# A change to a kernel

A Trainium2 kernel in raw Bass. Each change is traced through the code before it is run; then its result is given, and at the end why.

## The inputs

The reference program's inputs, by name, type and shape:

~~~text
x: float32 [8, 128, 512]
ctx_4096: float32 [8, 128, 512]
fside_Bx32xSxS2_0: float32 [8, 32, 128, 128]
mask_BxSxS2_bk0: bool [8, 128, 128]
L0_attn_up_w: float32 [128, 512]
L0_attn_gate_w: float32 [128, 512]
L0_attn_local_point: float32 [128]
L0_attn_local_approx_output: float32 [512, 128]
L0_attn_fuse_weight: float32 [512, 128, 6]
L0_attn_discount_factor: float32 [6]
L0_attn_ffn_gate_w: float32 [1248, 512]
L0_attn_ffn_up_w: float32 [1248, 512]
L0_attn_ffn_down_w: float32 [512, 1248]
L0_xattn_Wq: float32 [512, 4096]
L0_xattn_Wk: float32 [512, 4096]
L0_xattn_Wv: float32 [512, 4096]
L0_xattn_Wo: float32 [4096, 512]
L0_ffn_W_org: float32 [512, 512]
L0_ffn_lora_down: float32 [8, 512, 64]
L0_ffn_lora_up: float32 [8, 64, 512]
L0_ffn_lora_keys: float32 [8, 128]
L0_ffn_Wq: float32 [128, 512]
L1_attn_qkv_w: float32 [12288, 512]
L1_attn_out_w: float32 [512, 4096]
L1_attn_gate_w: float32 [4096, 512]
L1_attn_norm_w: float32 [4096]
L1_xattn_Wq: float32 [512, 512]
L1_xattn_Wk: float32 [512, 128]
L1_xattn_Wv: float32 [512, 128]
L1_xattn_Wo: float32 [512, 512]
L1_ffn_weight_q3: int8 [8192, 12]
L1_ffn_weight_norm: float32 [8192, 1]
L1_ffn_bias: float32 [512]
~~~

## The kernel

This version passes the check below. Parts that the changes do not touch are left out, as marked.

~~~python
import numpy as np
import concourse.bass as bass
from concourse import mybir
from contextlib import ExitStack
FP32 = mybir.dt.float32
F32R = mybir.dt.float32r
I32 = mybir.dt.int32
U8 = mybir.dt.uint8
ACT = mybir.ActivationFunctionType
ALU = mybir.AluOpType
AX = mybir.AxisListType
P = 128
B, S, D = 8, 128, 512
T = B * S
KC = D // P
HALF = T // 2
HB = B // 2
NSLOT, PIECE = 5, 1024
TAYLOR = 7
FG = 5
FPAD = FG * 256
HG = 16
E, R = 8, 64
KVH, GQ, HD = 8, 4, 16
EPS = 1e-5
MASKED = 1e30
PJ_PER = dict(ln=B, taylor=4, ffn=FG * 8, l0x=HG * 16, l0f=2 * B, l1a=HG * 20, l1xv=4, l1f=4)
PJ_ORDER = ["ln0", "taylor", "ffn", "l0x", "l0f", "l1a", "l1xv", "ln4", "l1f", "ln5"]
OU_PER = dict(taylor=B, ffn=FG * B, l0x=HG * B, l0f=B, l1a=HG * B, l1x=B, l1f=B)
OU_ORDER = ["taylor", "ffn", "l0x", "l0f", "l1a", "l1x", "l1f"]
CONSTS_IN = ["identity", "local_point", "discount", "bias", "lora_keys", "lora_wq", "expert_rows", "norm_w",
             "one", "block_mask", "q3", "q3_norm"]
FFN_STEPS = [("F", 0), ("F", 1), ("O", 0), ("F", 2), ("O", 1), ("F", 3), ("O", 2), ("O", 3)]
# ... lines 34 to 38 left out
def halves(engine, groups, half, tail=True):
    last = groups - 1
    half((0, 0), None)
    with engine.Fori(0, last) as i:
        half((i, 1), (i, 0))
        half((i + 1, 0), (i, 1))
    half((last, 1), (last, 0))
    if tail:
        half(None, (last, 1))
def starts(order, per):
    at, out = 0, {}
    for name in order:
        out[name] = at
        at += per["ln" if name[:2] == "ln" else name]
    return out
PJ = starts(PJ_ORDER, PJ_PER)
HI = starts(PJ_ORDER, {k: v if k in ("ln", "l1f") else 0 for k, v in PJ_PER.items()})
OU = starts(OU_ORDER, OU_PER)
SC = dict(l0x=0, l1a=HG * B, l1x=2 * HG * B)
PV = dict(l0x=0, l1a=HG * B)
KG = 4
NG = B * KVH // KG
LNV = [0, 1, 3, 5, 7, 8]
LT = [None, 0, B, 2 * B]
SLOT = dict(
# ... lines 64 to 73 left out
def build(nc, a):
    ctx = ExitStack()
    with ctx:
        def sb(name, shape, dt=FP32):
            return ctx.enter_context(nc.sbuf_tensor(name, shape, dt))
        def psum(name):
            return ctx.enter_context(nc.psum_tensor(name, [P, 512], FP32))
        def sem(name):
            return ctx.enter_context(nc.semaphore(name))
        RAW = sb("raw", [P, NSLOT, PIECE])
        WH = sb("w_hi", [P, NSLOT, PIECE], F32R)
        WL = sb("w_lo", [P, NSLOT, PIECE], F32R)
        X = sb("x", [P, B, D])
        XTH = sb("xt_hi", [P, KC, T], F32R)
        XTL = sb("xt_lo", [P, KC, T], F32R)
        with ExitStack() as shared:
            KW = shared.enter_context(nc.sbuf_tensor("keys_whole", [P, 2, T], FP32))
        CH = sb("ctx_hi", [P, KC, T], F32R)
        CL = sb("ctx_lo", [P, KC, T], F32R)
        NA = 4096
        with ExitStack() as shared:
            QK = shared.enter_context(nc.sbuf_tensor("queries_keys", [P, 4, 512], FP32))
            VT = shared.enter_context(nc.sbuf_tensor("values", [P, HB, 256], FP32))
            TA = shared.enter_context(nc.sbuf_tensor("probs_turned", [P, 2, 256], FP32))
        with ExitStack() as shared:
            AF = shared.enter_context(nc.sbuf_tensor("act_whole", [P, 3072], FP32))
        AH = sb("act_hi", [P, NA], F32R)
        with ExitStack() as shared:
            SQ = shared.enter_context(nc.sbuf_tensor("sumsq", [P, B, 256], FP32))
            G = shared.enter_context(nc.sbuf_tensor("gate", [P, 2, 512], FP32))
        with ExitStack() as shared:
            TW = shared.enter_context(nc.sbuf_tensor("turned_whole", [P, KG, 512], FP32))
        AL = sb("act_lo", [P, NA], F32R)
        with ExitStack() as shared:
            FS = shared.enter_context(nc.sbuf_tensor("side", [P, 2, HB, 2, S], FP32))
        KX = sb("keys_blocked", [P, 8, 2 * S])
        with ExitStack() as shared:
            M = shared.enter_context(nc.sbuf_tensor("mask_bias", [P, B, S], FP32))
            MI = shared.enter_context(nc.sbuf_tensor("mask_int", [P, B, S // 4], I32))
        with ExitStack() as shared:
            Y = shared.enter_context(nc.sbuf_tensor("y", [P, B, D], FP32))
        VP = sb("values_padded", [P, 2, PIECE])
        W3 = sb("w3", [P, 2 * PIECE])
        W8 = sb("w3_bytes", [P, 2 * PIECE], U8)
        PR = sb("probs", [P, 4, 512])
        DT = sb("decay", [P, 256])
        IDN = sb("identity", [P, P])
        BIAS = sb("bias", [P, D])
        Q3 = sb("q3_packed", [P, 4, 16 * 3], I32)
        QN = sb("q3_norm", [P, 4, 16])
        QT = sb("q3_tmp", [P, 4, 64], I32)
        QU = sb("q3_tmp2", [P, 4, 64], I32)
        QN2 = sb("q3_norm2", [P, 64])
        ST = sb("bn_stats", [P, B, 6])
        MV = sb("bn_mean_var", [P, B, 2])
        VE = sb("var_eps", [P, B])
        SD = sb("std", [P, B])
        RS = sb("rstd", [P, B])
        LP = sb("local_point", [P, 1])
        DC = sb("discount", [P, 6])
        CE = sb("coef_exp", [P, 6])
        MX = sb("row_max", [P, 4, 4])
        NM = sb("neg_max", [P, 4, 4])
        SU = sb("row_sum", [P, 4, 2])
        SM = sb("row_sum_min", [P, 2])
        RC = sb("row_recip", [P, 4 * GQ])
        SUMS = sb("row_sums", [P, 4 * GQ])
        KEYS = sb("lora_keys", [P, E])
        with ExitStack() as shared:
            QI = shared.enter_context(nc.sbuf_tensor("q3_int", [P, 4, 64, 3], I32))
        LQ = sb("lora_wq", [P, KC, P])
        SEL = sb("expert_rows", [E, KC, P])
        XM = sb("x_sum", [P, KC, B])
        LQT = sb("lora_q", [P, B])
        LS = sb("lora_exp", [B, E])
        LSM = sb("lora_stats", [B, 4])
        LCO = sb("lora_coef", [B, E])
        LCT = sb("lora_coef_t", [E, B])
        LCR = sb("lora_coef_rows", [P, KC, B])
        NW = sb("norm_w", [P, 2 * HG])
        ONE = sb("one", [P, 1])
        BM = sb("block_mask", [P, 2])
        SS = sb("mean_sq", [P, B])
        SSD = sb("mean_sq_std", [P, B])
        YR = sb("y_scale", [P, B])
# ... lines 159 to 192 left out
        kr_full, kr_out, kx_ready, q_full, q_out = (sem(n) for n in ("kr_full", "kr_out", "kx_ready", "q_full", "q_out"))
        gs_full, lx_nm, lx_exp, lx_sum, lx_rc, lx_pn, tn_full, tn_out, pg_full, lx_on = (sem(n) for n in
            ("gs_full", "lx_nm", "lx_exp", "lx_sum", "lx_rc", "lx_pn", "tn_full", "tn_out", "pg_full", "lx_on"))
        dq, w_deq, bias_added = sem("dq"), sem("w_deq"), sem("bias_added")
        def f32(ap):
            return ap.bitcast(FP32)
        def wslot(t, s, cols):
            return t[:, s, :].rearrange("p (c n) -> p c n", n=cols)
        def wpair(t, slots, c, cols):
            return wslot(t, slots[c // 2], cols)[:, c % 2, :]
        def heads_of(which, h, j):
            return QK[:, 2 * which + h, j * S:(j + 1) * S]
        def tile_b(t):
            return t[:, 3584:3840]
        def grp(t, m):
            return t[:, m * 512:(m + 1) * 512]
        V1 = 4 * HALF
        ON1 = V1 + B * P
        def pads(b):
            return VP[:, b % 2, 0:2 * P]
        BASE_SLOTS, DOWN_SLOTS, UP_SLOTS = (2, 3), (4, 0), (1, 2)
        WQ_SLOTS, WO_SLOTS, L1F_SLOTS = (1, 2), (4, 3), (1, 2)
        FSF = FS[:, :, :, :, :].rearrange("p a b h s -> p (a b h s)")
        TY = [FSF[:, n * 512:(n + 1) * 512] for n in range(4)]
        MF = M[:, :, :].rearrange("p b s -> p (b s)")
        GT = [FSF[:, 0:256], FSF[:, 256:512]]
        SQT = [FSF[:, 512:768], FSF[:, 768:1024]]
        F = FSF[:, 1024:2048].rearrange("p (a n) -> p a n", a=2)
        HF = [MF[:, 0:512], MF[:, 512:1024]]
        SG = PR[:, 0, :]
        def part(t, j):
            return t[:, j // 2, (j % 2) * 256:(j % 2 + 1) * 256]
        def score(j):
            return sc[j // 2][:, (j % 2) * 256:(j % 2 + 1) * 256]
        def turned_probs(j):
            return tp[:, (j % 2) * 256:(j % 2 + 1) * 256]
        def nth(base, i, per, j):
            return i * per + (base + j), (base + j) % 2
# ... lines 231 to 235 left out
        CONSTS = [IDN[:], LP[:], DC[:], BIAS[:], KEYS[:], LQ[:], SEL[:], NW[:], ONE[:], BM[:], Q3[:], QN[:]]
        @block.sync
        def _(sp):
            def load(s, k, src):
                if not isinstance(k, int) or k > 0:
                    sp.wait_ge(w_ready[s], k)
                sp.dma_start(RAW[:, s, :], src).then_inc(w_in[s], 16)
            def load_ctx(c):
                if c >= 2:
                    sp.wait_ge(c_ready, c - 1)
                sp.dma_start(FSF[:, (c % 2) * T:(c % 2 + 1) * T], a["ctx_t"][c]).then_inc(c_in[c % 2], 16)
# ... lines 247 to 256 left out
            def load_l0x(i, n):
                s = L0X_SLOTS[n]
                src = a["l0x_w"][i, n] if isinstance(i, int) else a["l0x_w"][bass.ds(i, 1), n].rearrange("a p n -> (a p) n")
                load(s, i + SLOT["l0x"][s], src)
            def load_sides(i):
                for hf in range(2):
                    sp.wait_ge(sx_nm, i * B + (hf + 1) * HB)
                    src = a["side"][i, hf] if isinstance(i, int) else a["side"][bass.ds(i, 1), hf].rearrange("a p n -> (a p) n")
                    sp.dma_start(FS[:, hf].rearrange("p b h s -> p (b h s)"), src).then_inc(fs_in[hf], 16)
# ... lines 266 to 302 left out
        def _(pool):
            def hold(*waits):
                for s, v in waits:
                    pool.wait_ge(s, v)
                pool.sem_inc(passed, 1)
            def split_lo(s, k):
                pool.wait_ge(w_hi[s], k + 1)
                pool.tensor_tensor(WL[:, s, :], RAW[:, s, :], f32(WH[:, s, :]), ALU.subtract).then_inc(w_ready[s], 1)
            def split(s, k, free=None):
                pool.wait_ge(w_in[s], k * 16 + 16)
                hold(*([free] if free else []))
                pool.tensor_tensor(WH[:, s, :], RAW[:, s, :], ONE[:].broadcast_to((P, PIECE)), ALU.mult).then_inc(w_hi[s], 1)
                pool.wait_ge(w_hi[s], k + 1)
                pool.tensor_tensor(WL[:, s, :], RAW[:, s, :], f32(WH[:, s, :]), ALU.subtract).then_inc(w_ready[s], 1)
            def split_ctx():
                for c in range(KC):
                    src = FSF[:, (c % 2) * T:(c % 2 + 1) * T]
                    pool.wait_ge(c_in[c % 2], 16 * (c // 2 + 1))
                    pool.tensor_tensor(CH[:, c, :], src, ONE[:].broadcast_to((P, T)), ALU.mult).then_inc(c_hi, 1)
                    pool.wait_ge(c_hi, c + 1)
                    pool.tensor_tensor(CL[:, c, :], src, f32(CH[:, c, :]), ALU.subtract).then_inc(c_ready, 1)
# ... lines 324 to 335 left out
            def add_masks(i):
                for hf in range(2):
                    pool.wait_ge(fs_in[hf], i * 16 + 16)
                    for h in range(2):
                        pool.tensor_tensor(FS[:, hf, :, h, :], FS[:, hf, :, h, :], M[:, hf * HB:(hf + 1) * HB, :],
                                           ALU.add).then_inc(fm_ready[hf], 1)
            pool.wait_ge(ln_x, 2 * B)
            split(0, SLOT["l0x"][0], (pj_full, PJ["l0x"]))
# ... lines 344 to 371 left out
            def both_heads(hf):
                at = slice(hf * HB, (hf + 1) * HB)
                pool.wait_ge(la_sqa, (HG - 1) * B + (hf + 1) * HB + 2)
                pool.tensor_tensor(SQ[:, at, 0:S], SQ[:, at, 0:S], SQ[:, at, S:2 * S], ALU.add).then_inc(la_ssq, 1)
            for s in (3, 0):
                split_lo(s, SLOT["l1x"][s])
# ... lines 378 to 382 left out
            def block_keys(n):
                b, part = n // 2, n % 2
                if n >= 2:
                    pool.wait_ge(gs_full, KG * (n - 1))
                pool.wait_ge(kr_out, 2 * (b // HB) + 2)
                pool.tensor_tensor(KX[:, n % 2, :].rearrange("p (j s) -> p j s", j=2),
                                   KW[:, part, b * S:(b + 1) * S].unsqueeze(1).broadcast_to((P, 2, S)),
                                   BM[:].unsqueeze(2).broadcast_to((P, 2, S)), ALU.mult).then_inc(kx_ready, 1)
            def pad_values(b):
                if b >= 2:
                    pool.wait_ge(pg_full, 2 * (b - 1))
                for part in range(2):
                    v = V1 + b * P + part * 64
                    dst = pads(b)[:, part * P:(part + 1) * P].rearrange("p (k w) -> p k w", w=2 * HD)
                    pool.tensor_tensor(dst[:, :, part * HD:(part + 1) * HD],
                                       AF[:, v:v + 64].rearrange("p (k w) -> p k w", w=HD),
                                       ONE[:].unsqueeze(2).broadcast_to((P, KG, HD)), ALU.mult).then_inc(pad_ready, 1)
            def normalise(n, g):
                pool.wait_ge(lx_rc, n * KG + g + 1)
                p = PR[:, g, :].rearrange("p (h s) -> p h s", h=GQ)
                pool.tensor_tensor(p, p, RC[:, g * GQ:(g + 1) * GQ].unsqueeze(2).broadcast_to((P, GQ, S)),
                                   ALU.mult).then_inc(lx_pn, 1)
# ... lines 405 to 422 left out
        def _(pe):
            def mm3(out, w, x, first=True, last=True):
                (wh, wl), (xh, xl) = w, x
                pe.matmul(out, wh, xh, start=first, stop=False)
                pe.matmul(out, wh, xl, start=False, stop=False)
                return pe.matmul(out, wl, xh, start=False, stop=last)
            def pj_free(n):
                if not isinstance(n, int) or n >= 2:
                    pe.wait_ge(pj_done, n - 1)
            def ou_free(n):
                if not isinstance(n, int) or n >= 2:
                    pe.wait_ge(x_done, n - 1)
            def layer_norm(l):
                turn(l, range(B))
            def turn(l, batches):
                for b in batches:
                    n = PJ[f"ln{l}"] + b
                    pe.wait_ge(ln_x, B * l + b + 1)
                    pj_free(n)
                    for c in range(KC):
                        last = pe.transpose(pj[n % 2][:, c * P:(c + 1) * P], PR[:, b % 2, c * P:(c + 1) * P], IDN[:])
                    last.then_inc(pj_full, 1)
            def turn_rows(l, batches):
                for b in batches:
                    pe.wait_ge(ln_x, B * l + b + 1)
                    if LT[l] + b >= 2:
                        pe.wait_ge(lt_done, LT[l] + b - 1)
                    for c in range(KC):
                        last = pe.transpose(sc[b % 2][:, c * P:(c + 1) * P], PR[:, 2 + b % 2, c * P:(c + 1) * P], IDN[:])
                    last.then_inc(lt_full, 1)
            def project(fill, w, x, width=512):
                n, bank = fill
                pj_free(n)
                for c in range(KC):
                    last = mm3(pj[bank][:, 0:width], w(c), x(c), c == 0, c == KC - 1)
                last.then_inc(pj_full, 1)
            def both(ts, f):
                return tuple(f(t) for t in ts)
            XT, C, W, A = (XTH, XTL), (CH, CL), (WH, WL), (AH, AL)
            def wide(x, hf):
                return lambda c: both(x, lambda t: t[:, c, hf * HALF:(hf + 1) * HALF])
            def rows(x, b):
                return lambda c: both(x, lambda t: t[:, c, b * S:(b + 1) * S])
            def wcols(s, j, cols=256, width=P):
                return lambda c: both(W, lambda t: wslot(t, s, cols)[:, c, j * width:(j + 1) * width])
            def wrows(s):
                return lambda c: both(W, lambda t: wpair(t, s, c, 512))
            def ready(s, k):
                pe.wait_ge(w_ready[s], k + 1)
# ... lines 472 to 492 left out
            def ffn_half(now, before):
                for kind, n in FFN_STEPS:
                    ffn_step(now, before, kind, n)
# ... lines 496 to 521 left out
            def l0x_half(now, before):
                for kind, n in L0X_STEPS:
                    l0x_step(now, before, kind, n)
                    if not before and kind == "F" and n in (1, 2):
                        turn_rows(1, (2 * n + 2, 2 * n + 3))
# ... lines 527 to 583 left out
            def l0x_tail(kind, n):
                l0x_step(None, (HG - 1, 1), kind, n)
            def base(b):
                n, bank = nth(PJ["l0f"], 0, 0, b)
                if b == 0:
                    for s in BASE_SLOTS:
                        ready(s, SLOT["l0f"][s])
                pe.wait_ge(lt_done, LT[2] + b + 1)
                pj_free(n)
                for c in range(KC):
                    last = mm3(pj[bank][:], rows(XT, b)(c), wrows(BASE_SLOTS)(c), c == 0, c == KC - 1)
                last.then_inc(pj_full, 1)
            def down(hf, e):
                if hf == 0 and e == 0:
                    for s in DOWN_SLOTS:
                        ready(s, SLOT["l0f"][s])
                w = lambda c: both(W, lambda t: wpair(t, DOWN_SLOTS, c, 512)[:, e * P:(e + 1) * P])
                project(nth(PJ["l0f"], 0, 0, B + hf * 4 + e), w, wide(XT, hf))
            def up(hf, b):
                if b == 0:
                    pe.wait_ge(lf_lo, 4 * hf + 4)
                    if hf == 0:
                        ready(1, SLOT["l0f"][1])
                        ready(2, SLOT["l0f_up"])
                n, bank = nth(OU["l0f"], 0, 0, hf * HB + b)
                ou_free(n)
                for e in range(KC):
                    last = mm3(ou[bank][:], both(A, lambda t: grp(t, 4 * hf + e)[:, b * S:(b + 1) * S]),
                               wcols(UP_SLOTS[e // 2], 0, 512, 512)(e % 2), e == 0, e == KC - 1)
                last.then_inc(ou_full, 1)
# ... lines 614 to 665 left out
            def l1a_half(now, before):
                for kind, n in L1A_STEPS:
                    l1a_step(now, before, kind, n)
                    if not before and kind == "F" and n in (1, 2):
                        turn_rows(3, (2 * n + 2, 2 * n + 3))
            def l1a_step(now, before, kind, n):
                if now if kind in "FS" else before:
# ... lines 673 to 679 left out
                    if kind == "F" and n < 6:
# ... lines 681 to 683 left out
                        project(nth(PJ["l1a"], i, 20, hf * 10 + n), wcols(s, n % 2), wide(XT, hf))
                    elif kind == "F":
                        if hf == 0 and n == 6:
                            ready(1, i + SLOT["l1a"][1])
                        project(nth(PJ["l1a"], i, 20, hf * 10 + n), rows(XT, hf * HB + n - 6), wcols(1, 0, 256, 256), 256)
                    elif kind == "S":
                        pe.wait_ge(pj_done, i * 20 + (PJ["l1a"] + hf * 10 + 4))
                        pe.wait_ge(sc_done, i * B + (SC["l1a"] + hf * HB + 2))
                        if not before:
                            pe.wait_ge(lt_done, LT[3] + B)
                        for j in range(HB):
# ... lines 695 to 697 left out
                            last.then_inc(sc_full, 1)
                    elif kind == "V":
                        if n == 0:
                            pe.wait_ge(pj_done, i * 20 + (PJ["l1a"] + hf * 10 + 10))
                        pe.wait_ge(sc_done, t + (SC["l1a"] + 3))
                        pe.wait_ge(pv_done, t + (PV["l1a"] + 1))
                        for h in range(2):
                            last = pe.matmul(pv[:, h * S:(h + 1) * S], VT[:, n, h * S:(h + 1) * S],
                                             part(PR, n)[:, h * S:(h + 1) * S], start=True, stop=True)
                        last.then_inc(pv_full, 1)
                    else:
# ... lines 709 to 718 left out
            def values_turned(hf):
                project(nth(PJ["l1xv"], 0, 0, hf), wcols(0, 0), wide(C, hf))
            def keys(hf, m):
                bank = key_banks[hf][m]
                for c in range(KC):
                    last = mm3(bank[:], wcols(3, m)(c), wide(C, hf)(c), c == 0, c == KC - 1)
                if m == 1:
                    last.then_inc(kr_full, 1)
            def sums(hf):
                pe.wait_ge(la_ssq, hf + 1)
                if hf:
                    pe.wait_ge(la_v, 1)
                for b in range(hf * HB, (hf + 1) * HB):
                    last = pe.matmul(tp[:, b:b + 1], SQ[:, b, 0:S], ONE[:], start=True, stop=True)
                last.then_inc(la_ss, 1)
            def tail(kind, n):
                for k, m in L1A_STEPS:
                    if (k, m) == (kind, n):
                        l1a_step(None, (HG - 1, 1), kind, n)
# ... lines 738 to 760 left out
            pe.wait_ge(pv_done, PV["l1a"] + HG * B + 1)
            keys(1, 0)
            pe.wait_ge(la_v, 3)
            keys(1, 1)
            def queries(hf, c):
                n = hf * KC + c
                bank = ou[0] if hf else query_banks[c]
                if n == 0:
                    pe.wait_ge(x_done, OU["l1x"])
                if n == 2:
                    pe.wait_ge(kr_out, 3)
                if n == 3:
                    pe.wait_ge(q_out, 1)
                if n in (4, 5):
                    pe.wait_ge(x_done, OU["l1x"] + n - 2)
                if n in (6, 7):
                    pe.wait_ge(q_out, n)
                for k in range(KC):
                    w = both(W, lambda t: wpair(t, WQ_SLOTS, k, 512)[:, c * P:(c + 1) * P])
                    last = mm3(bank[:], w, wide(XT, hf)(k), k == 0, k == KC - 1)
                last.then_inc(q_full, 1)
            def scores(n):
                b, part = n // 2, n % 2
                pe.wait_ge(kx_ready, n + 1)
                pe.wait_ge(q_out, b // HB * KC + 2 * part + 2)
                if n:
                    pe.wait_ge(lx_exp, n * KG)
                else:
                    pe.wait_ge(pj_done, PJ["ln4"] + B)
                for h in range(2):
                    for g in range(KG):
                        r = slice(32 * g, 32 * g + 32)
                        at = (2 * part + h) * HALF + b % HB * S
                        last = pe.matmul(score_banks[g][:, h * 256:(h + 1) * 256], AF[r, at:at + S], KX[r, n % 2, :],
                                         start=True, stop=True)
                        if h:
                            last.then_inc(gs_full, 1)
            def transposes(n, g):
                t = n * KG + g
                pe.wait_ge(lx_pn, t + 1)
                if t >= 2:
                    pe.wait_ge(tn_out, t - 1)
                else:
                    pe.wait_ge(kr_out, 4)
                    pe.wait_ge(q_out, 2)
                for h in range(GQ):
                    last = pe.transpose(turn_banks[t % 2][:, h * S:(h + 1) * S], PR[:, g, h * S:(h + 1) * S], IDN[:])
                last.then_inc(tn_full, 1)
            def values(n):
                b, part = n // 2, n % 2
                pe.wait_ge(tn_out, (n + 1) * KG)
                pe.wait_ge(pad_ready, n + 1)
                if part == 0 and b:
                    pe.wait_ge(on_done, b)
                if n == 0:
                    pe.wait_ge(q_out, 3)
                for g in range(KG):
                    at = part * P + 32 * g
                    last = pe.matmul(pv[32 * g:32 * g + 32, :], pads(b)[:, at:at + 32], TW[:, g, :],
                                     start=part == 0, stop=part == 1)
                last.then_inc(pg_full, 1)
            def output(b):
                pe.wait_ge(on_done, b + 1)
                pe.wait_ge(x_done, OU["l1x"] + b)
                pe.wait_ge(q_out, 4 if b < 2 else 5 if b == 2 else 8)
                if b == 0:
                    ready(4, SLOT["l1x"][4])
                    ready(3, SLOT["l1x_o"])
                for c in range(KC):
                    last = mm3(ou[0][:], both(A, lambda t: t[:, ON1 + c * P:ON1 + (c + 1) * P]),
                               wrows(WO_SLOTS)(c), c == 0, c == KC - 1)
                last.then_inc(ou_full, 1)
            def turned_weights(c):
                n, bank = nth(PJ["l1f"], 0, 0, c)
                if c == 0:
                    pe.wait_ge(w_deq, 12)
                    pe.wait_ge(lx_exp, NG * KG)
                pj_free(n)
                for o in range(KC):
                    last = pe.transpose(pj[bank][:, o * P:(o + 1) * P], W3[:, o * 512 + c * P:o * 512 + (c + 1) * P], IDN[:])
                last.then_inc(pj_full, 1)
            turn(4, range(0, 4))
            pe.wait_ge(pj_done, PJ["ln4"] + HB)
            for s in WQ_SLOTS:
                ready(s, SLOT["l1x"][s])
            queries(0, 0)
            turn(4, range(4, 6))
            queries(0, 1)
            turn(4, range(6, B))
            queries(0, 2)
            scores(0)
            queries(0, 3)
            for n in range(NG):
                transposes(n, 0)
                if n + 1 < NG:
                    scores(n + 1)
                for g in range(1, KG):
                    transposes(n, g)
                if n % 2 == 0 and n:
                    output(n // 2 - 1)
                values(n)
                for c in {5: (0,), 6: (1,), 7: (2, 3)}.get(n, ()):
                    queries(1, c)
            turned_weights(0)
            turned_weights(1)
            output(B - 1)
            turned_weights(2)
            turned_weights(3)
            layer_norm(5)
            for b in range(B):
                n, bank = nth(OU["l1f"], 0, 0, b)
                pe.wait_ge(pj_done, PJ["ln5"] + b + 1)
                ou_free(n)
                for c in range(KC):
                    last = mm3(ou[bank][:], rows(XT, b)(c), wrows(L1F_SLOTS)(c), c == 0, c == KC - 1)
                last.then_inc(ou_full, 1)
        @block.scalar
        def _(act):
            def hi(fill, dst, src, scale=1.0):
                act.wait_ge(pj_full, fill[0] + 1)
                act.activation(dst, src, ACT.Copy, scale=scale).then_inc(pj_hi, 1)
            def layer_norm(l):
                deviation(l)
                turned(l, range(B))
            def deviation(l):
                act.wait_ge(ln_var, LNV[l] + 1)
                act.activation(SD[:], VE[:], ACT.Sqrt).then_inc(ln_std, 1)
            def half_deviation(l, hf):
                at = slice(hf * HB, (hf + 1) * HB)
                act.wait_ge(ln_var, LNV[l] + hf + 1)
                act.activation(SD[:, at], VE[:, at], ACT.Sqrt).then_inc(ln_std, 1)
            def rows_hi(l, batches):
                for b in batches:
                    act.wait_ge(lt_full, LT[l] + b + 1)
                    act.activation(XTH[:, :, b * S:(b + 1) * S], sc[b % 2][:].rearrange("p (c s) -> p c s", c=KC),
                                   ACT.Copy).then_inc(lt_hi, 1)
            def turned(l, batches):
                for b in batches:
                    n, bank = nth(PJ[f"ln{l}"], 0, 0, b)
                    hi((n, bank), XTH[:, :, b * S:(b + 1) * S], pj[bank][:].rearrange("p (c s) -> p c s", c=KC))
            def weight_hi(s, k):
                act.wait_ge(w_in[s], k * 16 + 16)
                act.wait_ge(w_hi[s], k)
                act.activation(WH[:, s, :], RAW[:, s, :], ACT.Copy).then_inc(w_hi[s], 1)
# ... lines 905 to 934 left out
            def l0x_half(now, before):
                for kind, n in L0X_STEPS:
                    l0x_step(now, before, kind, n)
                    if not before and kind == "F" and n in (1, 2):
                        rows_hi(1, (2 * n + 2, 2 * n + 3))
            def l0x_step(now, before, kind, n):
                if now if kind in "FS" else before:
                    if kind in "FS":
                        i, hf = now
                    else:
                        i, hf = before
                        t = i * B + (hf * HB + n)
                    def exps(j):
                        act.wait_ge(sx_nm, i * B + (hf * HB + j + 9))
                        for h in range(2):
                            p = part(PR, j)[:, h * S:(h + 1) * S]
                            last = act.activation(p, p, ACT.Exp, bias=NM[:, j, h:h + 1], accum_out=SU[:, j, h:h + 1])
                        last.then_inc(sx_exp, 1)
                    if kind == "F":
# ... lines 954 to 960 left out
                        if n in (6, 7):
                            exps(n - 4)
                        if hf and n in (1, 3, 7):
                            slot = {1: 3, 3: 4, 7: 0}[n]
# ... lines 965 to 980 left out
            def l0x_tail(kind, n):
                l0x_step(None, (HG - 1, 1), kind, n)
# ... lines 983 to 1011 left out
            def l1a_half(now, before):
                for kind, n in L1A_STEPS:
                    l1a_step(now, before, kind, n)
                    if not before and kind == "F" and n in (1, 2):
                        rows_hi(3, (2 * n + 2, 2 * n + 3))
            def l1a_step(now, before, kind, n):
                if now if kind in "FS" else before:
# ... lines 1019 to 1023 left out
                    if kind == "O":
                        if hf and n == 3:
                            act.wait_ge(ou_full, t + (OU["l1a"] + 1))
                            weight_hi(2, i + (SLOT["l1a"][2] + 1))
                    elif kind == "F":
                        m, bank = nth(PJ["l1a"], i, 20, hf * 10 + n)
                        act.wait_ge(pj_full, m + 1)
# ... lines 1031 to 1038 left out
                        if hf and n in (1, 3, 5, 9):
                            slot = {1: 3, 3: 4, 5: 0, 9: 1}[n]
                            weight_hi(slot, i + (SLOT["l1a"][slot] + 1))
                    elif kind == "V":
                        bank = n % 2
                        act.wait_ge(la_gt, t + 1)
# ... lines 1045 to 1049 left out
            def scale_std(hf):
                act.wait_ge(la_v, 2 * hf + 1)
                at = slice(hf * HB, (hf + 1) * HB)
                act.activation(SSD[:, at], SS[:, at], ACT.Sqrt).then_inc(la_a, 1)
            def values_out(f):
                n, bank = nth(PJ["l1xv"], 0, 0, f)
                act.wait_ge(pj_full, n + 1)
                act.wait_ge(pj_done, n)
                act.activation(TY[2 + f], pj[bank][:], ACT.Copy).then_inc(pj_done, 1)
            def keys_out(hf, m):
                act.activation(KW[:, m, hf * HALF:(hf + 1) * HALF], key_banks[hf][m][:], ACT.Copy).then_inc(kr_out, 1)
# ... lines 1061 to 1079 left out
            def queries(hf, c):
                n = hf * KC + c
                act.wait_ge(q_full, n + 1)
                if hf:
                    act.wait_ge(gs_full, (7 + c // 2) * KG)
                bank = ou[0] if hf else query_banks[c]
                act.activation(AF[:, c * HALF:(c + 1) * HALF], bank[:], ACT.Copy, scale=HD ** -0.5).then_inc(q_out, 1)
            def exps(n, g):
                t = n * KG + g
                act.wait_ge(lx_nm, t + 1)
                if n:
                    act.wait_ge(tn_full, t - KG + 1)
                for h in range(GQ):
                    last = act.activation(PR[:, g, h * S:(h + 1) * S], score_banks[g][:, h * S:(h + 1) * S], ACT.Exp,
                                          bias=NM[:, g, h:h + 1])
                last.then_inc(lx_exp, 1)
            def turned_out(n, g):
                t = n * KG + g
                act.wait_ge(tn_full, t + 1)
                if n:
                    act.wait_ge(pg_full, n)
                act.activation(TW[:, g, :], turn_banks[t % 2][:], ACT.Copy).then_inc(tn_out, 1)
            def heads(b):
                act.wait_ge(pg_full, 2 * b + 2)
                act.wait_ge(ou_full, OU["l1x"] + b)
                act.activation(AH[:, ON1:ON1 + 512], pv[:], ACT.Copy).then_inc(lx_on, 1)
            turned(4, range(6))
            queries(0, 0)
            turned(4, range(6, B))
            queries(0, 1)
            queries(0, 2)
            weight_hi(3, SLOT["l1x_o"])
            exps(0, 0)
            queries(0, 3)
            for g in range(1, KG):
                exps(0, g)
            for n in range(NG - 1):
                turned_out(n, 0)
                turned_out(n, 1)
                if n == 6:
                    queries(1, 0)
                exps(n + 1, 0)
                turned_out(n, 2)
                exps(n + 1, 1)
                turned_out(n, 3)
                exps(n + 1, 2)
                if n % 2:
                    heads(n // 2)
                exps(n + 1, 3)
                if n == 6:
                    queries(1, 1)
                if n == 7:
                    queries(1, 2)
                    queries(1, 3)
            for g in range(KG):
                turned_out(NG - 1, g)
            heads(B - 1)
            def weights_hi(c):
                fill = nth(PJ["l1f"], 0, 0, c)
                hi(fill, wpair(WH, L1F_SLOTS, c, 512), pj[fill[1]][:])
            weights_hi(0)
            weights_hi(1)
            deviation(5)
            weights_hi(2)
            weights_hi(3)
            turned(5, range(B))
        @block.vector
        def _(dve):
            def lo(fill, hi_at, dst, src, hi_part, scale=None):
                dve.wait_ge(pj_hi, hi_at + 1)
                if scale is None:
                    dve.tensor_tensor(dst, src, f32(hi_part), ALU.subtract).then_inc(pj_done, 1)
                else:
                    dve.scalar_tensor_tensor(dst, src, scale, f32(hi_part), ALU.mult, ALU.subtract).then_inc(pj_done, 1)
            def add_output(n, bank, dst):
                dve.wait_ge(ou_full, n + 1)
                dve.tensor_tensor(dst, dst, ou[bank][:], ALU.add).then_inc(x_done, 1)
            def add_output_b(n, bank, b):
                add_output(n, bank, X[:, b, :])
            def add_last(n, bank, b):
                add_output(n, bank, X[:, b, :])
                dve.wait_ge(x_done, n + 1)
                dve.bn_stats(ST[:, b, :], X[:, b, :]).then_inc(ln_stat, 1)
            def layer_norm(l):
                if l:
                    dve.wait_ge(x_done, OU["l1f"])
                if l == 0:
                    for b in range(B):
                        dve.bn_stats(ST[:, b, :], X[:, b, :]).then_inc(ln_stat, 1)
                deviation(l)
                normed(l)
            def deviation(l):
                dve.wait_ge(ln_stat, B * (l + 1))
                for b in range(B):
                    last = dve.bn_aggr(MV[:, b, :], ST[:, b, :])
                last.then_inc(ln_aggr, 1)
                dve.wait_ge(ln_aggr, LNV[l] + 1)
                dve.tensor_scalar(VE[:], MV[:, :, 1], EPS, None, ALU.add).then_inc(ln_var, 1)
            def normed(l, between=None):
                dve.wait_ge(ln_std, LNV[l] + 1)
                dve.reciprocal(RS[:], SD[:]).then_inc(ln_rstd, 1)
                dve.wait_ge(ln_rstd, LNV[l] + 1)
                def turned(b):
                    n, bank = nth(PJ[f"ln{l}"], 0, 0, b)
                    at = (slice(None), slice(None), slice(b * S, (b + 1) * S))
                    lo((n, bank), HI[f"ln{l}"] + b, XTL[at], pj[bank][:].rearrange("p (c s) -> p c s", c=KC), XTH[at])
# ... lines 1186 to 1196 left out
            def half_deviation(l, hf):
                dve.wait_ge(ln_stat, B * l + (hf + 1) * HB)
                for b in range(hf * HB, (hf + 1) * HB):
                    last = dve.bn_aggr(MV[:, b, :], ST[:, b, :])
                last.then_inc(ln_aggr, 1)
                dve.wait_ge(ln_aggr, LNV[l] + hf + 1)
                at = slice(hf * HB, (hf + 1) * HB)
                dve.tensor_scalar(VE[:, at], MV[:, at, 1], EPS, None, ALU.add).then_inc(ln_var, 1)
            def half_rstd(l, hf):
                at = slice(hf * HB, (hf + 1) * HB)
                dve.wait_ge(ln_std, LNV[l] + hf + 1)
                dve.reciprocal(RS[:, at], SD[:, at]).then_inc(ln_rstd, 1)
                dve.wait_ge(ln_rstd, LNV[l] + hf + 1)
            def row(l, b):
                if b >= 2:
                    dve.wait_ge(lt_full, LT[l] + b - 1)
                dve.tensor_scalar(PR[:, 2 + b % 2, :], X[:, b, :], MV[:, b, 0:1], RS[:, b:b + 1],
                                  ALU.subtract, ALU.mult).then_inc(ln_x, 1)
            def row_lo(l, b):
                at = (slice(None), slice(None), slice(b * S, (b + 1) * S))
                turned = sc[b % 2][:].rearrange("p (c s) -> p c s", c=KC)
                dve.wait_ge(lt_hi, LT[l] + b + 1)
                last = dve.tensor_tensor(XTL[at], turned, f32(XTH[at]), ALU.subtract)
                if l == 2:
                    last = dve.tensor_reduce(XM[:, :, b], turned, axis=AX.X, op=ALU.add)
                last.then_inc(lt_done, 1)
            SHR, SHL, AND, OR = ALU.logical_shift_right, ALU.logical_shift_left, ALU.bitwise_and, ALU.bitwise_or
            FIELDS = [((0, 0, 7),), ((0, 3, 7),), ((0, 6, 3), (1, 1, 2)), ((1, 1, 7),), ((1, 4, 7),),
                      ((1, 7, 1), (2, 3, 1)), ((2, 2, 7),), ((2, 5, 7),)]
            FIELD_END = [1 + sum(2 if len(f) == 1 else 4 for f in FIELDS[:v]) for v in range(9)]
            def widen():
                dve.tensor_copy(QI[:], Q3[:].bitcast(U8).rearrange("p o (n k) -> p o n k", k=3)).then_inc(dq, 1)
                norm = QN[:].rearrange("p o g -> p (o g)")
                dve.tensor_tensor(QN2[:], norm, norm, ALU.add)
            def unpack(v):
                n, field = FIELD_END[v], FIELDS[v]
# ... lines 1233 to 1242 left out
                dve.tensor_copy(W8[:, :].rearrange("p (n v) -> p n v", v=8)[:, :, v],
                                QT[:].rearrange("p o n -> p (o n)")).then_inc(dq, 1)
            def dequantise(part):
                n = part * 512
                at = slice(n, n + 512)
                g = slice(n // 32, n // 32 + 16)
                norm = QN[:].rearrange("p o g -> p (o g)")
                wg = W3[:, at].rearrange("p (g n) -> p g n", n=32)
                if part == 0:
                    dve.wait_ge(dq, FIELD_END[8])
                dve.tensor_scalar(W3[:, at], W8[:, at], 1.0 / 7.0, None, ALU.mult).then_inc(w_deq, 1)
                dve.wait_ge(w_deq, 3 * part + 1)
                dve.tensor_tensor(wg, wg, QN2[:, g].unsqueeze(2).broadcast_to((P, 16, 32)), ALU.mult).then_inc(w_deq, 1)
                dve.wait_ge(w_deq, 3 * part + 2)
                dve.tensor_tensor(wg, wg, norm[:, g].unsqueeze(2).broadcast_to((P, 16, 32)), ALU.subtract).then_inc(w_deq, 1)
            dve.sem_inc(sc_done, 2)
# ... lines 1259 to 1265 left out
            def taylor_outputs(hf):
                for b in range(HB):
                    dve.wait_ge(ou_full, OU["taylor"] + hf * HB + b + 1)
                    xb = X[:, hf * HB + b, :]
                    dve.tensor_tensor(xb, xb, taylor_banks[hf][b][:], ALU.add).then_inc(x_done, 1)
            for hf in range(2):
                up, delta, keep = TY[0], TY[1], TY[2]
# ... lines 1273 to 1307 left out
                def chunk_lo(i, hf, j):
                    dve.wait_ge(ff_hi, i * 4 + (2 * hf + j + 1))
                    g = 2 * hf + j
                    dve.tensor_tensor(grp(AL, g), HF[j], f32(grp(AH, g)), ALU.subtract).then_inc(ff_lo, 1)
# ... lines 1312 to 1332 left out
            def ffn_output(i, hf, f):
                m, bank = nth(OU["ffn"], i, B, hf * HB + f)
                (add_last if isinstance(i, int) and i == FG - 1 else add_output_b)(m, bank, hf * HB + f)
# ... lines 1336 to 1355 left out
            dve.tensor_scalar(MF, MI[:].bitcast(U8).rearrange("p b s -> p (b s)"), -1.0, MASKED,
                              ALU.add, ALU.mult).then_inc(m_ready, 1)
            row_lo(1, 4)
            row(1, 6)
# ... lines 1360 to 1363 left out
            def l0x_half(now, before):
                for kind, n in L0X_STEPS:
                    l0x_step(now, before, kind, n)
# ... lines 1367 to 1381 left out
                def normalise(i, hf, j):
                    t = i * B + (hf * HB + j)
                    dve.wait_ge(sx_exp, t + 1)
                    dve.tensor_scalar(SM[:], SU[:, j, :], 1e-30, None, ALU.max).then_inc(sx_sm, 1)
                    dve.wait_ge(sx_sm, t + 1)
                    dve.reciprocal(RC[:, 0:2], SM[:]).then_inc(sx_rc, 1)
                    dve.wait_ge(sx_rc, t + 1)
                    p = part(PR, j).rearrange("p (h s) -> p h s", h=2)
                    dve.tensor_tensor(p, p, RC[:, 0:2].unsqueeze(2).broadcast_to((P, 2, S)), ALU.mult).then_inc(sx_pn, 1)
# ... lines 1391 to 1413 left out
            def l0x_tail(kind, n):
                l0x_step(None, (HG - 1, 1), kind, n)
            def add_base(b):
                n, bank = nth(PJ["l0f"], 0, 0, b)
                dve.wait_ge(pj_full, n + 1)
                dve.wait_ge(pj_done, n)
                dve.tensor_tensor(X[:, b, :], X[:, b, :], pj[bank][:], ALU.add).then_inc(pj_done, 1)
            half_deviation(2, 0)
            l0x_tail("T", 0)
# ... lines 1423 to 1484 left out
            def add_up(b):
                n, bank = nth(OU["l0f"], 0, 0, b)
                add_last(n, bank, b)
# ... lines 1488 to 1520 left out
            def l1a_step(now, before, kind, n):
                def decayed(i, hf, j):
                    t = i * B + (hf * HB + j)
                    if hf == 0 and j == 0:
                        dve.wait_ge(dt_in, i * 16 + 16)
                    dve.wait_ge(sc_full, i * B + (SC["l1a"] + hf * HB + 2 * (j // 2) + 2))
                    dve.tensor_tensor(part(PR, j), score(j), DT[:], ALU.mult).then_inc(sc_done, 1)
                if now if kind in "FS" else before:
                    if kind in "FS":
# ... lines 1530 to 1533 left out
                    if kind == "F":
# ... lines 1535 to 1546 left out
                        if isinstance(i, int) and i == HG - 1:
                            if n == 0:
                                widen()
                            elif n < 9:
                                unpack(n - 1)
                    elif kind == "S":
                        decayed(i, hf, 0)
                        decayed(i, hf, 1)
                    elif kind == "V":
                        bank, b = n % 2, hf * HB + n
                        dve.wait_ge(pv_full, t + (PV["l1a"] + 1))
# ... lines 1558 to 1562 left out
                        dve.wait_ge(pv_done, t + (PV["l1a"] + 2))
                        dve.tensor_tensor(SQ[:, b, :], SQ[:, b, :], SQT[bank], ALU.add).then_inc(la_sqa, 1)
                    else:
                        m, bank = nth(OU["l1a"], i, B, hf * HB + n)
                        add_output(m, bank, Y[:, hf * HB + n, :])
            halves(dve, HG, l1a_half, tail=False)
            def mean_square(hf):
                at = slice(hf * HB, (hf + 1) * HB)
                dve.wait_ge(la_ss, hf + 1)
                dve.tensor_scalar(SS[:, at], tp[:, at], 1.0 / (2 * HG * P), EPS, ALU.mult, ALU.add).then_inc(la_v, 1)
            def scaled(hf):
                at = slice(hf * HB, (hf + 1) * HB)
                dve.wait_ge(la_a, hf + 1)
                dve.reciprocal(YR[:, at], SSD[:, at]).then_inc(la_v, 1)
            def add_scaled(b):
                dve.wait_ge(la_v, 2 * (b // HB) + 2)
                dve.scalar_tensor_tensor(X[:, b, :], Y[:, b, :], YR[:, b:b + 1], X[:, b, :],
                                         ALU.mult, ALU.add).then_inc(la_y, 1)
            def stats(b):
                dve.wait_ge(la_y, b + 1)
                dve.bn_stats(ST[:, b, :], X[:, b, :]).then_inc(ln_stat, 1)
# ... lines 1584 to 1601 left out
            normed(4)
            def row_max(n, g):
                dve.wait_ge(gs_full, n * KG + g + 1)
                dve.tensor_reduce(NM[:, g, :], score_banks[g][:].rearrange("p (h s) -> p h s", h=GQ),
                                  axis=AX.X, op=ALU.max, negate=True).then_inc(lx_nm, 1)
            def row_sums(n, g):
                t = n * KG + g
                at = slice(g * GQ, (g + 1) * GQ)
                dve.wait_ge(lx_exp, t + 1)
                dve.tensor_reduce(SUMS[:, at], PR[:, g, :].rearrange("p (h s) -> p h s", h=GQ),
                                  axis=AX.X, op=ALU.add).then_inc(lx_sum, 1)
                dve.wait_ge(lx_sum, t + 1)
                dve.reciprocal(RC[:, at], SUMS[:, at]).then_inc(lx_rc, 1)
            def heads(b):
                dve.wait_ge(lx_on, b + 1)
                at = slice(ON1, ON1 + 512)
                dve.tensor_tensor(AL[:, at], pv[:], f32(AH[:, at]), ALU.subtract).then_inc(on_done, 1)
            def add(b):
                n = OU["l1x"] + b
                add_output(n, 0, X[:, b, :])
                dve.wait_ge(x_done, n + 1)
                dve.bn_stats(ST[:, b, :], X[:, b, :]).then_inc(ln_stat, 1)
            dequantise(0)
            dequantise(1)
            for g in range(KG):
                row_max(0, g)
            dve.wait_ge(w_hi[3], SLOT["l1x_o"] + 1)
            dve.tensor_tensor(WL[:, 3, :], RAW[:, 3, :], f32(WH[:, 3, :]), ALU.subtract).then_inc(w_ready[3], 1)
            for g in range(KG):
                row_sums(0, g)
            for n in range(NG - 1):
                for g in range(KG):
                    row_max(n + 1, g)
                if n in (0, 1):
                    dequantise(2 + n)
                row_sums(n + 1, 0)
                row_sums(n + 1, 1)
                if n % 2 == 0 and n:
                    add(n // 2 - 1)
                row_sums(n + 1, 2)
                if n % 2:
                    heads(n // 2)
                row_sums(n + 1, 3)
            heads(B - 1)
            def weights_lo(c):
                fill = nth(PJ["l1f"], 0, 0, c)
                lo(fill, HI["l1f"] + c, wpair(WL, L1F_SLOTS, c, 512), pj[fill[1]][:], wpair(WH, L1F_SLOTS, c, 512))
            weights_lo(0)
            weights_lo(1)
            add(B - 1)
            dve.wait_ge(x_done, OU["l1f"])
            deviation(5)
            weights_lo(2)
            weights_lo(3)
            normed(5)
            for b in range(B):
                dve.tensor_tensor(X[:, b, :], X[:, b, :], BIAS[:], ALU.add).then_inc(bias_added, 1)
            for b in range(B):
                n, bank = nth(OU["l1f"], 0, 0, b)
                dve.wait_ge(bias_added, b + 1)
                add_output(n, bank, X[:, b, :])
def arr(a):
    return np.ascontiguousarray(a)
def blocks(w):
    return w.reshape(-1, P, w.shape[-1]).transpose(1, 0, 2)
def kernel(**inputs):
# ... lines 1668 to 1679 left out
    def in_cols(w):
        return w.reshape(-1, 256, KC, P).transpose(0, 3, 2, 1).reshape(-1, P, PIECE)
    def out_rows(w):
        return w.reshape(-1, 2, P, 512).transpose(0, 2, 1, 3).reshape(-1, P, PIECE)
    def square(w):
        return blocks(w).reshape(P, 2, PIECE).transpose(1, 0, 2)
# ... lines 1686 to 1698 left out
    wv[:, :P] = g[X1 + "Wv"]
    wo = square(g[X1 + "Wo"].reshape(2, KG, GQ, HD, D).transpose(2, 1, 0, 3, 4).reshape(D, D))
    wq = square(g[X1 + "Wq"].reshape(D, 2, KG, 2, 2, HD).transpose(0, 1, 3, 2, 4, 5).reshape(D, D))
    l1x = np.concatenate([blocks(wk).reshape(1, P, PIECE), wo[:1], blocks(wv).reshape(1, P, PIECE), wq, wo[1:]])
    side = g["fside_Bx32xSxS2_0"].reshape(2, HB, HG, 2, S, S).transpose(2, 0, 4, 1, 3, 5).reshape(HG, 2, P, 1024)
# ... lines 1704 to 1724 left out
    for name, v in arrays.items():
        v = arr(v)
        sent["in_" + name] = v
        aps[name] = nc.dram_tensor("in_" + name, v.shape, mybir.dt.from_np(v.dtype), kind="ExternalInput").ap()
    aps["out"] = nc.dram_tensor("out_x", (B, S, D), FP32, kind="ExternalOutput").ap()
# ... lines 1730 to 1733 left out
~~~

## The check

Each version is built for the chip and then run in the instruction-level simulator with its race detector on. The run must end, and the outputs must be finite and agree with the reference within bounds. A version can fail by a data race, a semaphore race, a deadlock, NaN or inf, wrong values, a read of memory that it has not written, or a refusal by the build. The simulator fills memory that was never written with NaN and refuses most reads of bytes that still belong to an earlier tile.

## Change 1, to the kernel above

~~~diff
--- before.py
+++ after.py
@@ -779,16 +779,17 @@
                     w = both(W, lambda t: wpair(t, WQ_SLOTS, k, 512)[:, c * P:(c + 1) * P])
                     last = mm3(bank[:], w, wide(XT, hf)(k), k == 0, k == KC - 1)
                 last.then_inc(q_full, 1)
-            def scores(n):
+            def scores(n, two):
                 b, part = n // 2, n % 2
-                pe.wait_ge(kx_ready, n + 1)
-                pe.wait_ge(q_out, b // HB * KC + 2 * part + 2)
+                if two == 0:
+                    pe.wait_ge(kx_ready, n + 1)
+                    pe.wait_ge(q_out, b // HB * KC + 2 * part + 2)
                 if n:
-                    pe.wait_ge(lx_exp, n * KG)
-                else:
+                    pe.wait_ge(lx_exp, (n - 1) * KG + 2 * two + 2)
+                elif two:
                     pe.wait_ge(pj_done, PJ["ln4"] + B)
                 for h in range(2):
-                    for g in range(KG):
+                    for g in (2 * two, 2 * two + 1):
                         r = slice(32 * g, 32 * g + 32)
                         at = (2 * part + h) * HALF + b % HB * S
                         last = pe.matmul(score_banks[g][:, h * 256:(h + 1) * 256], AF[r, at:at + S], KX[r, n % 2, :],
@@ -848,14 +849,15 @@
             queries(0, 1)
             turn(4, range(6, B))
             queries(0, 2)
-            scores(0)
+            scores(0, 0)
+            scores(0, 1)
             queries(0, 3)
             for n in range(NG):
-                transposes(n, 0)
-                if n + 1 < NG:
-                    scores(n + 1)
-                for g in range(1, KG):
-                    transposes(n, g)
+                for two in range(2):
+                    if n + 1 < NG:
+                        scores(n + 1, two)
+                    transposes(n, 2 * two)
+                    transposes(n, 2 * two + 1)
                 if n % 2 == 0 and n:
                     output(n // 2 - 1)
                 values(n)
@@ -1114,18 +1116,18 @@
             for g in range(1, KG):
                 exps(0, g)
             for n in range(NG - 1):
+                exps(n + 1, 0)
                 turned_out(n, 0)
+                exps(n + 1, 1)
                 turned_out(n, 1)
                 if n == 6:
                     queries(1, 0)
-                exps(n + 1, 0)
+                if n % 2 == 0 and n:
+                    heads(n // 2 - 1)
+                exps(n + 1, 2)
                 turned_out(n, 2)
-                exps(n + 1, 1)
+                exps(n + 1, 3)
                 turned_out(n, 3)
-                exps(n + 1, 2)
-                if n % 2:
-                    heads(n // 2)
-                exps(n + 1, 3)
                 if n == 6:
                     queries(1, 1)
                 if n == 7:
@@ -1627,21 +1629,26 @@
                 row_max(0, g)
             dve.wait_ge(w_hi[3], SLOT["l1x_o"] + 1)
             dve.tensor_tensor(WL[:, 3, :], RAW[:, 3, :], f32(WH[:, 3, :]), ALU.subtract).then_inc(w_ready[3], 1)
-            for g in range(KG):
-                row_sums(0, g)
+            row_sums(0, 0)
+            row_sums(0, 1)
             for n in range(NG - 1):
-                for g in range(KG):
-                    row_max(n + 1, g)
+                row_max(n + 1, 0)
+                row_max(n + 1, 1)
+                row_sums(n, 2)
+                row_sums(n, 3)
+                row_max(n + 1, 2)
+                if n % 2 == 0 and n:
+                    heads(n // 2 - 1)
+                row_max(n + 1, 3)
                 if n in (0, 1):
                     dequantise(2 + n)
                 row_sums(n + 1, 0)
+                if n % 2 and n > 1:
+                    add(n // 2 - 1)
                 row_sums(n + 1, 1)
-                if n % 2 == 0 and n:
-                    add(n // 2 - 1)
-                row_sums(n + 1, 2)
-                if n % 2:
-                    heads(n // 2)
-                row_sums(n + 1, 3)
+            row_sums(NG - 1, 2)
+            row_sums(NG - 1, 3)
+            add(B - 2)
             heads(B - 1)
             def weights_lo(c):
                 fill = nth(PJ["l1f"], 0, 0, c)
~~~

### Trace

1. The diff, hunk by hunk.
 - PE `scores(n, two)`: does banks g = 2·two and 2·two+1 only. The `kx_ready` and `q_out` waits stay for two = 0. The `lx_exp` target becomes (n-1)·4 + 2·two + 2. For n = 0, the `pj_done` wait stays only for two = 1.
 - PE driver: `scores(0, 0)`, `scores(0, 1)`. Each trip then runs scores(n+1,0), transposes 0 and 1, scores(n+1,1), transposes 2 and 3. `output`, `values` and the `queries(1, c)` table are unchanged.
 - ACT loop: exps(n+1,g) precedes turned_out(n,g). `heads(n // 2 - 1)` moves to even n, before exps(n+1,2). `queries(1, 0)` sits after turned_out(6,1).
 - DVE loop: row_sums 2 and 3 are delayed by one trip. `heads` moves to even n. `add(n // 2 - 1)` moves from even n to odd n > 1. `add(B - 2)` comes after the loop.

2. Constants: B = 8, KG = 4, KC = 4, HB = 4, NG = 8·8/4 = 16. DVE and ACT loops run n = 0..14, and the PE loop runs n = 0..15. HALF = 512.

3. Does the split `gs_full` count still name the right bank? Matmuls with h = 1 increment in order g0, g1, then g2, g3. `row_max(n, g)` waits `n * KG + g + 1`: for n = 1 that is 5, 6, 7, 8, met by scores(1,0) twice and scores(1,1) twice. The Trainium skill's TensorE page states that matmuls complete in program order, so the count names the bank.

4. Is a score bank overwritten before its exp has read it? scores(1,0) waits lx_exp 2 (exps(0,0), exps(0,1)) and scores(1,1) waits 4. A middle trip, scores(8,0), waits 30 and covers exps(7,1). The last, scores(15,1), waits 60. exps(n,g) itself waits `lx_nm`, so row_max has also finished. NM[:, g] is rewritten only after `gs_full` of that bank, hence after its exp. This closes on `pe.wait_ge(lx_exp, (n - 1) * KG + 2 * two + 2)`.

5. scores(0,0) no longer waits for `pj_done`. Which banks are g = 0 and 1? The definition of `score_banks` is left out. The other waits place queries in ou and pv (`x_done`, `kr_out, 3`), and turned banks need `kr_out, 4` and `q_out, 2`. The score set is therefore the two sc and two pj banks, but their order is not printed. The `elif two` form fits sc first. For sc, the last l1a "V" step waits sc_done 127 + 128 + 3 = 258, which is every score read including the initial 2. No finding rests on the unseen order.

6. PR, RC and SUMS with delayed row_sums. exps(n+1,2) waits `tn_full` for transposes(n,2). That transpose waits `lx_pn`, which waits `lx_rc`, issued after `lx_sum`. So PR[:, 2] is read before it is overwritten. The row_sums order is (0,0), (0,1), (0,2), (0,3), (1,0), ... and stays monotone in t, so `lx_sum` and `lx_rc` counts fit.

7. KX: block_keys(n) overwrites the slot after gs_full 4(n-1), which is all of scores(n-2), both parts. scores(n,1) follows scores(n,0) on PE, which waited for `kx_ready`. AF: ACT queries(1,0) waits gs_full 28, after scores 0..6. This closes.

8. First trip for progress. PE S(1,0) needs lx_exp 2. T(0,0) and T(0,1) need row_sums(0,0) and (0,1), done before the DVE loop. ACT E(1,0) needs row_max(1,0) and T(0,0). TO(0,0), E(1,1) and TO(0,1) follow. DVE row_sums(0,2), (0,3) need lx_exp 3 and 4, both already issued. S(1,1), row_max(1,2), T(0,2) (tn_out 1) and E(1,2) then run. V(0) needs tn_out 4, which TO(0,3) gives. The trip ends.

9. Trip n = 2. ACT heads(0) needs pg_full 2 (V(1)). DVE heads(0) follows row_max(3,2), fed by S(3,1). PE output(0) needs on_done 1. V(2) needs on_done 1 and tn_out 12. No cycle appears. add(0) runs in DVE n = 3 and output(1) at n = 4 needs x_done OU+1, which is met.

10. The `queries(1, c)` waits on `x_done` deserve the same pass. The code has n = hf·KC + c and `if n in (4, 5): pe.wait_ge(x_done, OU["l1x"] + n - 2)`. queries(1,0) waits OU+2, which is add(0) and add(1). It sits at the end of PE trip 5. add(1) is in DVE trip 5 (5//2 - 1 = 1), after row_sums(6,0). That needs E(6,0), fed by S(6,0) at the start of PE trip 5. This is met.

11. queries(1,1) has n = 5 and waits OU+3, so add(2) must be done. The table `{5: (0,), 6: (1,), 7: (2, 3)}` puts it at the end of PE trip 6, before scores(8,0), which opens PE trip 7. Where is add(2) now? `if n % 2 and n > 1: add(n // 2 - 1)` gives add(2) at n = 7 only. In DVE trip 7 the first instruction is row_max(8,0), with `dve.wait_ge(gs_full, n * KG + g + 1)` = 33. scores 0..7 supply exactly 32, and the 33rd increment belongs to scores(8,0).

12. Can anything else supply the third l1x increment of `x_done`? In this phase the printed increment is `add_output`, called by `add`. Output(2) itself is issued at PE trip 6: it needs on_done 3 (DVE heads(2), trip 6), x_done OU+2 and q_out 5, all reachable. Its result waits for add(2), which is behind row_max(8,0). scores(8,0) would also need q_out 8//8·4 + 2 = 6 (b = 4, b//HB = 1), and that sixth query is queries(1,1) too. Program order holds PE at queries(1,1) and DVE at row_max(8,0). In the old order add(2) was in DVE trip 6, before any row_max(8,·).

13. Remaining places. ACT then stops at exps(8,0), needing lx_nm 33, or later. The final `add(B - 2)` completes adds 0..6 in order. heads and add cover every b once. AH at ON1 is guarded by ou_full OU+b. Nothing there breaks the cycle.

14. Weighing: the unseen order of `score_banks` leaves at most a possible race. The cycle PE queries(1,1) → add(2) → row_max(8,0) → scores(8,0) → queries(1,1) holds on every schedule, since each link is an in-order queue or a printed wait. The forecast is a hang in the l1x phase at trip 6/7.

Verdict before the run: it deadlocks (chance of passing: 3 in 100).

### Result

The version deadlocked.

~~~text
DeadlockException: Deadlock detected!
simulate(): machine quiescent with 43 timeline(s) still parked — deadlock:
  core 0 I-260: parked on SemWait { wait: SyncWait { sync_type: semaphore, id: 142, ant_name: Some("x_done"), wait_mode: sem_ge_imm, wait_value: Some(321), wait_reg: None }, receive_overhead_ns: 0 }
  core 0 I-4169: parked on SemWait { wait: SyncWait { sync_type: semaphore, id: 142, ant_name: Some("x_done"), wait_mode: sem_ge_imm, wait_value: Some(315), wait_reg: None }, receive_overhead_ns: 29 }
  core 0 I-6022: parked on SemWait { wait: SyncWait { sync_type: semaphore, id: 189, ant_name: Some("q_full"), wait_mode: sem_ge_imm, wait_value: Some(6), wait_reg: None }, receive_overhead_ns: 4 }
  core 0 I-628: parked on SemWait { wait: SyncWait { sync_type: semaphore, id: 195, ant_name: Some("lx_rc"), wait_mode: sem_ge_imm, wait_value: Some(31), wait_reg: None }, receive_overhead_ns: 35 }
~~~

## Trying a fix

Step 11 found it. `x_done` 315 is 312 + 3, PE's `queries(1, 1)`; `q_full` 6 is ACT waiting for that query; `lx_rc` 31 is `normalise(7, 2)`. Only four of 43 waits are shown. The odd-trip `add` must return to even trips, making `add(B - 2)` redundant.

~~~diff
--- before.py
+++ after.py
@@ -1644,10 +1644,9 @@
                     dequantise(2 + n)
                 row_sums(n + 1, 0)
-                if n % 2 and n > 1:
+                if n % 2 == 0 and n:
                     add(n // 2 - 1)
                 row_sums(n + 1, 1)
             row_sums(NG - 1, 2)
             row_sums(NG - 1, 3)
-            add(B - 2)
             heads(B - 1)
             def weights_lo(c):
~~~

`add(2)` now runs in DVE trip 6, after `heads(2)`. Its `output(2)` needs `on_done` 3 and `q_out` 5, both reachable before `row_max(8, 0)`. The even trips 2 to 14 supply adds 0 to 6, and `add(B - 1)` remains, so `x_done` still gains eight counts. The main risk is a fault the hang hid: the Pool driver's order in later trips. This does not look likely. Chance of passing: 88 in 100.

The patched version passed the check.

The pass confirms that the restored parity breaks the cycle; the patched version was not run on a chip. It cures the fault and gives up the one-trip delay of `add`, keeping the rest of the change. "must return to even trips" is too strong: the code also allows `add(2)` in trip 7 ahead of `row_max(8, 0)`, untested. The patch makes two edits in one hunk, and neither edit ran alone.

## Why change 1 failed

The rule comes from the printed waits on engines that each execute in program order: an instruction may not stand behind a wait which only its own result can release. Before the change, `add(2)` stood in DVE trip 6, ahead of every `row_max(8, g)`. A chip would hang too, since the Trainium skill's page on debugging hangs names unsatisfiable semaphore waits as a cause (not run).

The trace in hindsight. The trace's forecast was right. Steps 10 to 12 decided it and named the cycle with its true counts.

Step 13 is false in "ACT then stops at exps(8,0), needing lx_nm 33, or later": ACT stops earlier, in `queries(1, 1)` of its trip 6, before `exps(8, 0)`.

Step 5 rested on the left-out definition of `score_banks`. The patched version keeps the same `elif two:` wait and passed, which clears it for the simulator.

To carry over. When an add or other drain moves to a later trip of a software-pipelined loop, recount every absolute wait on its semaphore in the other engines, special-trip work such as `queries(1, c)` included, and check that its new place is not behind a wait which that work must feed.
